# A change to a kernel

A Trainium2 kernel in raw Bass for eight cores. Each change is traced through the code before it is run; then its result is given, and at the end why.

## The inputs

The reference program's inputs, by name, type and shape, before any split over the cores:

~~~text
x: float32 [4, 512, 512]
ctx_2048: float32 [4, 512, 512]
L0_attn_Wq: float32 [512, 512]
L0_attn_bq: float32 [512]
L0_attn_Wk: float32 [512, 512]
L0_attn_bk: float32 [512]
L0_attn_Wv: float32 [512, 512]
L0_attn_bv: float32 [512]
L0_attn_Wo: float32 [512, 512]
L0_attn_bo: float32 [512]
L0_ffn_gate_w: float32 [2816, 512]
L0_ffn_down_w: float32 [512, 1408]
L0_ffn_gate_norm_w: float32 [512]
L0_ffn_down_norm_w: float32 [1408]
L1_attn_W_qkv: float32 [512, 6144]
L1_attn_conv_w: float32 [6144, 1, 4]
L1_attn_W_z: float32 [512, 2048]
L1_attn_W_b: float32 [512, 16]
L1_attn_W_a: float32 [512, 16]
L1_attn_dt_bias: float32 [16]
L1_attn_A_log: float32 [16]
L1_attn_norm_weight: float32 [128]
L1_attn_W_out: float32 [2048, 512]
L1_xattn_Wh: float32 [4, 128, 128]
L1_xattn_wg_w: float32 [512, 512]
L1_xattn_wo_w: float32 [512, 512]
L1_xattn_gn_gamma: float32 [512]
L1_xattn_gn_beta: float32 [512]
L1_ffn_Wc: float32 [1024, 512]
L1_ffn_temperature: float32 []
L1_ffn_genes: float32 [1024, 64]
L1_ffn_Wd: float32 [512, 64]
L1_ffn_Wu: float32 [512, 64]
L1_ffn_norm_w: float32 [512]
L1_ffn_scale: float32 []
~~~

## The kernel

This version passes the check below. Parts that the changes do not touch are left out, as marked.

~~~python
from contextlib import ExitStack
import numpy as np
import concourse.bass as bass
from concourse import mybir
F32 = mybir.dt.float32
BF16 = mybir.dt.bfloat16
ALU = mybir.AluOpType
ACT = mybir.ActivationFunctionType
AX = mybir.AxisListType
P = 128
CORES = 8
B, SEQ, D = 4, 512, 512
OWN = SEQ // CORES
# ... lines 14 to 16 left out
TILES = B * TPB
ROUND = 1.5 * 2.0 ** 23
FIRST_LEVEL = 5
(C_IDENT, C_AFTER, C_UPTO, C_NOTYET, C_HEADS, C_ONES) = range(6)
# ... lines 21 to 23 left out
class Steps:
    def __init__(self, sem, names):
        self.sem, self.names, self.last = sem, list(names), -1
        assert len(set(self.names)) == len(self.names)
    def start(self):
        return self.sem, len(self.names)
    def step(self, name):
        self.last = (self.last + 1) % len(self.names)
        assert self.names[self.last] == name, (self.names[self.last], name)
        return self.sem, 1
    def now(self, i, name):
        return self.sem, max(i * len(self.names) + len(self.names) + self.names.index(name) + 1, 1)
    def before(self, i, name):
        return self.now(i - 1, name)
def each(name, n):
    return [f"{name}{i}" for i in range(n)]
def wide(ap, n):
    return ap.unsqueeze(2).to_broadcast([ap.shape[0], ap.shape[1], n])
def linear_attention(nc, A, x_tok, squares, columns, psum):
    FIRST_BANK = 6
    with ExitStack() as ctx:
        def sb(name, shape, dt=F32):
            return ctx.enter_context(nc.sbuf_tensor("la_" + name, shape, dt))
# ... lines 47 to 50 left out
        x_t = [sb(f"x_t{d}", [P, KT, SEQ]) for d in range(2)]
        q_t, q_relu = sb("q_t", [P, KT, SEQ]), sb("q_relu", [P, KT, SEQ])
        k_lin, k_tok, v_tok = sb("k_lin", [P, TPB, D]), sb("k_tok", [P, TPB, D]), sb("v_tok", [P, TPB, KT, P + 1])
# ... lines 54 to 58 left out
        def sem(name):
            return ctx.enter_context(nc.semaphore("la_" + name))
        rows_in, x_t_in = sem("rows_in"), [sem(f"x_t_in{d}") for d in range(2)]
# ... lines 62 to 75 left out
        def _(sp):
# ... lines 77 to 89 left out
        def _(pe):
# ... lines 91 to 156 left out
        def _(act):
# ... lines 158 to 194 left out
        def _(pool):
# ... lines 196 to 211 left out
        def _(dve):
# ... lines 213 to 255 left out
def fetch_ternary(engine, A, raw, raw_in):
    for n in range(raw.shape[1]):
        src = A["gate_t"][n * P:(n + 1) * P, :] if n < KT else A["down_pieces"][n - KT]
        engine.dma_start(raw[:, n, :], src).then_inc(raw_in[n], 16)
def cross_attention(nc, A, x_tok, squares, columns, psum, raw, raw_in, w_tern, w_mean, inv_rms):
    G = P // 64
    with ExitStack() as ctx:
        def sb(name, shape, dt=F32):
            return ctx.enter_context(nc.sbuf_tensor("xa_" + name, shape, dt))
# ... lines 265 to 270 left out
        ident = squares[:, C_IDENT, :]
        groups = [(j, g) for j in range(KT) for g in range(G)]
        def sem(name):
            return ctx.enter_context(nc.semaphore("xa_" + name))
# ... lines 275 to 278 left out
        pe_turn = Steps(sem("pe_turn"), [f"turn{j}{g}" for j, g in groups])
# ... lines 280 to 287 left out
        _, N, WIDTH = w_tern.shape
# ... lines 289 to 298 left out
        def has(t):
            return 0 <= t < TILES
# ... lines 301 to 303 left out
        def _(sp):
# ... lines 305 to 312 left out
        def _(pool):
# ... lines 314 to 320 left out
            def add(t):
                pool.wait_ge(*scaled_did.now(t, "did"))
                pool.wait_ge(*mixed_did.now(t, "did"))
                pool.tensor_tensor(x_tok[:, t, :], x_tok[:, t, :], mixed[:, :], ALU.add).then_inc(*res_did.step("did"))
# ... lines 325 to 331 left out
        def _(pe):
            for e in (scored, pe_turn, pe_mix, pe_tern):
                pe.sem_inc(*e.start())
            def scores(t, j):
# ... lines 336 to 403 left out
        def _(act):
# ... lines 405 to 477 left out
        def _(dve):
# ... lines 479 to 501 left out
                dve.tensor_tensor(mixed[:, :], mix_bank[:, :], spread[:, :], ALU.mult).then_inc(*mixed_did.step("did"))
# ... lines 503 to 577 left out
def ternary_ffn(nc, A, x_tok, squares, columns, psum, w_tern, w_mean, inv_rms):
    INTER = A["down_t"].shape[0]
    IT = INTER // P
    CHUNK = INTER // 4
    S = 2
    with ExitStack() as ctx:
        def sb(name, shape, dt=F32):
            return ctx.enter_context(nc.sbuf_tensor("tf_" + name, shape, dt))
        gate_norm, down_norm = sb("gate_norm", [P, D]), sb("down_norm", [P, INTER])
        ident, live = sb("ident", [P, P], BF16), sb("live", [P, TILES])
        xn, xq = [sb(f"xn{s}", [P, D]) for s in range(S)], [sb(f"xq{s}", [P, D], BF16) for s in range(S)]
        xq_t = [sb(f"xq_t{s}", [P, KT, P], BF16) for s in range(S)]
        tanh = [sb(f"tanh{k}", [P, CHUNK]) for k in range(2)]
# ... lines 591 to 604 left out
        def sem(name):
            return ctx.enter_context(nc.semaphore("tf_" + name))
        norms_in, ident_ready, std_did, rstd_did, shift_did = (sem(n) for n in ("norms_in", "ident_ready", "std_did", "rstd_did", "shift_did"))
        PAIRS = TILES // S
# ... lines 609 to 617 left out
        dve_input, dve_gate, dve_output = (Steps(sem(n), names) for n, names in (
# ... lines 619 to 625 left out
        def has(i):
            return 0 <= i < PAIRS
        @block.sync
        def _(sp):
# ... lines 630 to 633 left out
        def _(pool):
# ... lines 635 to 662 left out
        def _(pe):
# ... lines 664 to 724 left out
        def _(act):
# ... lines 726 to 812 left out
        def _(dve):
# ... lines 814 to 863 left out
            def sums(i, s):
# ... lines 865 to 908 left out
            for t in range(DVE_TILES):
                dve.tensor_scalar(x_tok[:, t, :], x_tok[:, t, :], all_moments[:, t, 0:1], rstd[:, t:t + 1],
                                  ALU.subtract, ALU.mult)
def delta_attention(nc, A, x_tok, x_own, squares, columns, psum, later):
    H, C, S, TAPS, HP = 16, TPB, 2, 4, P // 2
    PAIRS = H * B // S
    Q, K, V, Z = range(4)
    HALO = OWN + TAPS - 1
    Z0 = 2 ** FIRST_LEVEL
    NB = P // Z0
# ... lines 919 to 924 stand in the diff
        x_t = outer.enter_context(nc.sbuf_tensor("da_x_t", [P, KT, B, SEQ], F32))
        sum_q = outer.enter_context(nc.sbuf_tensor("da_sum_q", [P, OWN_TILES, H], F32))
# ... lines 927 to 932 left out
        with ExitStack() as ctx:
            def sb(name, shape, dt=F32):
                return ctx.enter_context(nc.sbuf_tensor("da_" + name, shape, dt))
            def sem(name):
                return ctx.enter_context(nc.semaphore("da_" + name))
            def two(name, shape, dt=F32):
                return [sb(f"{name}{s}", shape, dt) for s in range(S)]
            ident = squares[:, C_IDENT, :]
            dt_bias, neg_a = sb("dt_bias", [P, H]), sb("neg_a", [P, H])
            taps = sb("taps", [P, H, 3 * TAPS])
# ... lines 943 to 949 stand in the diff
            v_feat, half_tanh = two("v_feat", [P, SEQ]), two("half_tanh", [P, SEQ])
            sums, eps_sums, inv_sums = (sb(n, [P, S, C]) for n in ("sums", "eps_sums", "inv_sums"))
# ... lines 952 to 958 stand in the diff
                                         .rearrange("p (c h) -> p c h", h=H) for n in range(4))
            w_ba = v_tok[3][:, 0, 0, :].rearrange("p (c n) -> p c n", c=KT)
            ba_rows = v_tok[3][:, 1, :, :].rearrange("p c n -> p (c n)")
            blocks_in, blocks_inv = (sb(n, [BLOCKS, Z0, Z0]) for n in ("blocks_in", "blocks_inv"))
            outer_product = sb("outer_product", [BLOCKS, Z0 * Z0 // 4])
            p_t = [sb(f"p_t{d}", [P, S, OWN]) for d in range(2)]
            rest, delta, state, rhs = (two(n, [P, P]) for n in ("rest", "delta", "state", "rhs"))
            o_state = sb("o_state", [P, P])
            conv_q, square_q = sb("conv_q", [P, B, OWN]), sb("square_q", [P, B, OWN])
            q_own = [sb(f"q_own{d}", [P, B, OWN]) for d in range(HEADS)]
            z_gate = [sb(f"z_gate{d}", [P, OWN_TILES, P]) for d in range(HEADS)]
            project_bank, turn_bank = psum[0:2], psum[2]
            invert_bank, scan_bank, side_bank = psum[3:5], psum[5:7], psum[7]
            first, second = ([bank[:, n * P:(n + 1) * P] for bank in scan_bank] for n in range(2))
            within, recalled, scores = (side_bank[:, n * P:(n + 1) * P] for n in range(3))
# ... lines 974 to 988 stand in the diff
            pe_out = Steps(sem("pe_out"), ["out"])
            pe_query = Steps(sem("pe_query"), ["q", "z", "norms"])
            act_project = staged("act", "project", ["tap_k", "tanh_k", "tap_v", "tanh_v"])
            act_turn = staged("act", "turn", ["k_tok", "sums", "v_tok"])
            act_root = Steps(sem("act_root"), ["root"])
            act_invert = staged("act", "invert", ["yt5", "yt6"])
            act_side = Steps(sem("act_side"), each("decay", S))
# ... lines 996 to 1002 left out
            dve_invert = staged("dve", "invert", ["t5", "u5", "u_left", "u_right", "u_decay"])
            dve_scores = Steps(sem("dve_scores"), ["p_t"])
# ... lines 1005 to 1012 stand in the diff
            grams_out, u_in = ([sem(f"{n}{d}") for d in range(2)] for n in ("grams_out", "u_in"))
            block = ctx.enter_context(nc.Block())
            def blocks(ap):
                return ap.rearrange("p (c n) -> p c n", n=P)
# ... lines 1017 to 1019 left out
            def has(i):
                return 0 <= i < PAIRS
            def at(i, s):
                return i // 2, i % 2 * 2 + s
            def chunks_of(i, s, ap):
                h, b = at(i, s)
                return ap[:, b * C:(b + 1) * C, h]
            def chunk_of(i, s, c, ap):
                h, b = at(i, s)
                return ap[:, b * C + c, h:h + 1]
            def own_rows(s):
                return slice(s * OWN, (s + 1) * OWN)
            def keys(i, s, c):
                return k_feat[i % KEYS][:, s, c * P:(c + 1) * P]
            def inverse(i, s):
                return u_both[i % 2][:, s]
            def n_t(i, s):
                return n_both[i % GRAMS][:, s]
            def gain(i, s, c, which):
                return scales[:, i % SCALES, s, which, c:c + 1]
            @block.sync
            def _(sp):
                sp.dma_start(w_ba, A["w_ba"].rearrange("(c p) n -> p c n", p=P)).then_inc(once_in, 16)
                sp.dma_start(dt_bias[:, :], A["dt_bias"].partition_broadcast(P)).then_inc(once_in, 16)
                sp.dma_start(neg_a[:, :], A["a_log"].partition_broadcast(P)).then_inc(once_in, 16)
                sp.dma_start(taps[:, :, :], A["conv"].rearrange("p (h k) -> p h k", h=H)).then_inc(once_in, 16)
                sp.dma_start(norm_col[:, :], A["norm_col"]).then_inc(once_in, 16)
                for b in range(B):
                    sp.dma_start(x_own[own_rows(b % S), b // S, :], x_tok[P - OWN:P, b * C + C - 1, :]).then_inc(own_in, 16)
                def weights_of(h):
                    if h >= 2:
                        sp.wait_ge(*pe_project[1].now(2 * (h - 2) + 1, "v"))
# ... lines 1052 to 1057 stand in the diff
                def grams_of(i):
                    for s in range(S):
                        sp.wait_ge(*dve_turn[s].now(i, "n_t"))
# ... lines 1061 to 1078 left out
                def inverse_of(i):
                    for s in range(S):
                        sp.wait_ge(*pe_scan[s].now(i - 2, "w3"))
                    if i < 2:
                        sp.wait_ge(*pool_pre.now(0, f"zero{i}"))
                    for n in range(NB):
                        sp.dma_start(diagonal(u_both[i % 2], n), inverses[i % 2, n].rearrange("q r n -> r q n")).then_inc(u_in[i % 2], 16)
                for h in range(2):
                    weights_of(h)
                sp.wait_ge(*act_pre.now(0, "decay"))
# ... lines 1089 to 1100 stand in the diff
                        blocks_of(it // 2)
                    if it % 2 == 1 and has(it - 2):
                        inverse_of(it - 2)
                sp.wait_ge(*pe_project[1].now(PAIRS - 1, "v"))
                sp.wait_ge(*pe_query.now(H - 1, "z"))
# ... lines 1106 to 1112 stand in the diff
                    if n >= 8:
                        pe.wait_ge(*(dve_pre if n % 2 else act_pre).now(0, f"x_t{n - 8}"))
                    for j in range(C):
                        mm = pe.transpose(psum[n % 8][:, j * P:(j + 1) * P], x_tok[:, b * C + j, c * P:(c + 1) * P], ident)
                    mm.then_inc(*pe_pre.step(f"x_t{n}"))
                pe.wait_ge(*act_pre.now(0, f"x_t{TILES - 2}"))
                pe.wait_ge(*dve_pre.now(0, f"x_t{TILES - 1}"))
                def gates_and_decays():
# ... lines 1121 to 1127 left out
                    for c in range(C):
                        mm = pe.transpose(psum[7][:, c * P:(c + 1) * P], ba_rows[:, c * P:(c + 1) * P], ident)
                    mm.then_inc(*pe_pre.step("turn_ba"))
                def decay_sums():
                    pe.wait_ge(*dve_pre.now(0, "g_log"))
                    for out, which in ((psum[4][:, 0:TILES * H], C_UPTO), (psum[4][:, TILES * H:2 * TILES * H], C_AFTER),
                                       (psum[5][:, 0:TILES * H], C_ONES)):
# ... lines 1135 to 1141 stand in the diff
                        if c == 0 and n == 0:
                            pe.wait_ge(w_in[h % 2], 16 * (h // 2 + 1))
                            pe.wait_ge(*dve_project[s].now(i - 1, "tap_v3"))
                            if s == 0:
                                pe.wait_ge(*(dve_query.now(i // 2, "tap3") if i % 2 else dve_query.now(i // 2 - 1, "z_gate")))
# ... lines 1147 to 1163 left out
                def turn_v(i, s):
                    pe.wait_ge(*dve_project[s].now(i, "silu_v"))
                    pe.wait_ge(*(act_turn[0].now(i, "v_tok") if s else dve_turn[1].now(i, "n_t")))
                    for c in range(C):
                        mm = pe.transpose(turn_bank[:, c * P:(c + 1) * P], v_feat[s][:, c * P:(c + 1) * P], ident)
                    mm.then_inc(*pe_turn[s].step("v"))
                def norms(h):
                    pe.wait_ge(*act_query.now(h, "square"))
                    for t in range(OWN_TILES):
# ... lines 1173 to 1191 stand in the diff
                        pe.wait_ge(*dve_turned.now(i, "t"))
                        pe.wait_ge(*dve_invert[s].now(i - 1, "u_decay"))
                    else:
                        pe.wait_ge(*dve_invert[s].now(i, "u5"))
                    for left, right in pairs_of(l):
                        for c in range(C):
                            mm = pe.matmul(out[right, c * z:(c + 1) * z], n_t(i, s)[left, c, right], t_[left, s, c, 0:z],
                                           start=True, stop=True)
                    mm.then_inc(*pe_invert[s].step(f"yt{l}"))
                def off_both(i, s, l):
# ... lines 1202 to 1204 left out
                    if l == 5:
                        _, right = pairs_of(l)[0]
                        for c in range(C):
                            pe.matmul(out[right, (C + c) * z:(C + c + 1) * z], u[right, c, right], y[s][right, c, :],
                                      start=True, stop=True)
                    for left, right in pairs_of(l):
                        for c in range(C):
                            mm = pe.matmul(out[left, C * HP + c * z:C * HP + (c + 1) * z], y[s][right, c, :],
# ... lines 1213 to 1219 stand in the diff
                        mm = pe.matmul(scores[:, own_rows(s)], keys(i, s, C - 1), q_own[h % HEADS][:, b, :], start=True, stop=True)
                    mm.then_inc(*pe_scores.step("qk"))
                def weigh(i, s, c):
                    if c:
                        pe.wait_ge(*dve_scan[s].now(i, f"rhs{c}"))
                    else:
                        pe.wait_ge(*dve_invert[s].now(i, "u_decay"))
                        pe.wait_ge(*act_turn[s].now(i, "v_tok"))
                        pe.wait_ge(*act_scan[s].now(i - 1, "delta"))
                    pe.matmul(second[s], inverse(i, s)[:, c, :], rhs[s][:, :] if c else v_tok[i % VALUES][:, s, 0, :],
                              start=True, stop=True).then_inc(*pe_scan[s].step(f"w{c}"))
                def grow(i, s, c):
                    pe.wait_ge(*act_scan[s].now(i, f"rest{c}"))
                    pe.matmul(first[s], k_tok[i % TOKENS][:, s, c, :], rest[s][:, :], start=True, stop=True) \
                        .then_inc(*pe_scan[s].step(f"grow{c}"))
                def recall(i, s, c):
                    pe.wait_ge(*dve_scan[s].now(i, f"state{c - 1}"))
# ... lines 1237 to 1245 stand in the diff
                        pe.matmul(within[own_rows(s), :], p_t[i % 2][:, s, :], delta[s][:, :], start=True, stop=True)
                        mm = pe.matmul(recalled[own_rows(s), :], q_own[h % HEADS][:, b, :], state[s][:, :], start=True, stop=True)
                    mm.then_inc(*pe_out.step("out"))
# ... lines 1249 to 1263 left out
                for it in range(PAIRS + SOLVED + 1):
# ... lines 1265 to 1272 left out
                    if it == SOLVED:
                        pe.wait_ge(own_in, 32 * B)
                    products(0, 0, 0, 1)
                    scan(r, weigh, 0)
                    products(0, 0, 2, 3)
# ... lines 1278 to 1292 stand in the diff
                    products(0, 1, 0, 1)
                    scan(r, recall, 2)
# ... lines 1295 to 1299 left out
                    scan(r, grow, 2)
                    scan(n, off_both, 5)
# ... lines 1302 to 1309 stand in the diff
                        gram(a, 1)
                    scan(n, off_left, 6)
                    if has(a):
                        if a % 2 == 0:
                            own_queries(a // 2)
                        else:
# ... lines 1316 to 1321 stand in the diff
                        norms(a // 2)
                    if has(n):
                        queries(n)
                    if has(a):
                        turn_v(a, 0)
            @block.scalar
# ... lines 1328 to 1335 stand in the diff
                def gates_and_decays():
                    act.wait_ge(once_in, 80)
                    act.activation(neg_a[:, :], neg_a[:, :], ACT.Exp).then_inc(*act_pre.step("neg_a"))
                    act.wait_ge(*pe_pre.now(0, "ba"))
                    act.activation(ba_rows, psum[6][:, :], ACT.Copy).then_inc(*act_pre.step("ba_rows"))
                    act.wait_ge(*pe_pre.now(0, "turn_ba"))
                    act.activation(gains[:, 0, :, :].rearrange("p (b c) h -> p b c h", b=B),
                                   psum[7][:, :].rearrange("p (c b n) -> p b c n", c=C, b=B)[:, :, :, 0:H],
                                   ACT.Tanh, scale=0.5).then_inc(*act_pre.step("tanh"))
                    act.wait_ge(*dve_pre.now(0, "g_in"))
                    act.activation(g_abs[:, :, :], g_in[:, :, :], ACT.Abs).then_inc(*act_pre.step("abs"))
                    act.wait_ge(*act_pre.now(0, "abs"))
                    act.activation(g_exp[:, :, :], g_abs[:, :, :], ACT.Exp, scale=-1.0).then_inc(*act_pre.step("exp"))
                    act.wait_ge(*act_pre.now(0, "exp"))
                    act.activation(g_abs[:, :, :], g_exp[:, :, :], ACT.Ln, bias=columns[:, V_ONE:V_ONE + 1]) \
# ... lines 1351 to 1360 stand in the diff
                    if n == 0:
                        act.wait_ge(*pe_scan[s].now(i - KEYS, "state_k3"))
                    else:
                        act.wait_ge(*pe_turn[s].now(i - 1, "v"))
                    act.activation(v_feat[s][:, :] if n else k_feat[i % KEYS][:, s, :], project_bank[s][:, :], ACT.Copy,
                                   scale=taps[:, h, (K + n) * TAPS + 3:(K + n) * TAPS + 4]).then_inc(*act_project[s].step(f"tap_{name}"))
                def tanh(i, s, n, name):
# ... lines 1368 to 1390 left out
                def turned_v(i, s):
                    act.wait_ge(*pe_turn[s].now(i, "v"))
                    act.wait_ge(*dve_scan[s].now(i - VALUES, "rhs3"))
                    act.wait_ge(*act_root.now(i, "root"))
                    for c in range(C):
                        did = act.activation(v_tok[i % VALUES][:, s, c, :], turn_bank[:, c * P:(c + 1) * P], ACT.Copy,
# ... lines 1397 to 1405 stand in the diff
                    for left, right in pairs_of(l):
                        did = act.activation(y[right, :, :], invert_bank[s][right, 0:C * z].rearrange("p (c n) -> p c n", n=z),
                                             ACT.Copy, scale=-1.0)
                    did.then_inc(*act_invert[s].step(f"yt{l}"))
                def weighted(i, s, c):
                    act.wait_ge(*pe_scan[s].now(i, f"w{c}"))
# ... lines 1412 to 1502 left out
                squared_output(PAIRS - 2)
                squared_output(PAIRS - 1)
            @block.gpsimd
            def _(pool):
                for e in (pool_pre, pool_solve, pool_output, pool_decay):
                    pool.sem_inc(*e.start())
# ... lines 1509 to 1520 stand in the diff
                    pool.memset(blocks_inv[:, :, :], 0.0).then_inc(*pool_solve.step("clear"))
                    pool.wait_ge(*pool_solve.now(h, "clear"))
# ... lines 1523 to 1552 left out
            def _(dve):
# ... lines 1554 to 1560 left out
                    dve.tensor_scalar(neg_a[:, :], neg_a[:, :], -1.0, None, ALU.mult).then_inc(*dve_pre.step("neg_a"))
# ... lines 1562 to 1583 left out
                def conv_taps(i, s, n, name):
                    h, _ = at(i, s)
# ... lines 1586 to 1600 left out
                    dve.tensor_copy(sum_q[:, :, h], norm_sums).then_inc(*dve_query.step("norms"))
# ... lines 1602 to 1629 left out
                def new(s, rows, at, z):
                    return invert_bank[s][rows, at:at + C * z].rearrange("p (c n) -> p c n", n=z)
                def double5(i, s):
                    z = Z0
                    dve.wait_ge(*pe_invert[s].now(i, "uu5"))
                    left, right = pairs_of(5)[0]
                    dve.tensor_copy(t_[right, s, :, left], new(s, right, C * z, z)).then_inc(*dve_invert[s].step("t5"))
                    for left, right in pairs_of(5):
                        did = dve.tensor_copy(inverse(i, s)[left, :, right], new(s, left, C * HP, z))
                    did.then_inc(*dve_invert[s].step("u5"))
                def decayed_left(i, s):
                    u = inverse(i, s)
                    dve.wait_ge(*dve_invert[s].now(i, "u5"))
                    dve.wait_ge(*act_side.now(i, f"decay{s}"))
                    dve.tensor_tensor(u[:, :, 0:HP], u[:, :, 0:HP], d_t[s][:, :, 0:HP], ALU.mult).then_inc(*dve_invert[s].step("u_left"))
                def double6(i, s):
                    u = inverse(i, s)
                    dve.wait_ge(*pe_invert[s].now(i, "uu6"))
                    left, right = pairs_of(6)[0]
                    dve.tensor_tensor(u[right, :, right], u[right, :, right], d_t[s][right, :, right], ALU.mult) \
                        .then_inc(*dve_invert[s].step("u_right"))
                    dve.tensor_tensor(u[left, :, right], new(s, left, C * HP, HP), d_t[s][left, :, right], ALU.mult) \
                        .then_inc(*dve_invert[s].step("u_decay"))
                def end_invert(i):
                    dve.wait_ge(*pe_scores.now(i, "qk"))
                    dve.wait_ge(*pe_out.now(i - 2, "out"))
                    dve.wait_ge(*act_output.now(i - 1, "o_state"))
                    dve.wait_ge(*act_side.now(i, "decay1"))
                    for s in range(S):
                        did = dve.tensor_tensor(p_t[i % 2][:, s, :], scores[:, own_rows(s)], d_t[s][:, C - 1, P - OWN:P], ALU.mult)
                    did.then_inc(*dve_scores.step("p_t"))
                def taps_q(h):
                    for k in (1, 2, 3):
                        dve.wait_ge(*(act_query.now(h, "tap") if k == 1 else dve_query.now(h, f"tap{k - 1}")))
                        dve.scalar_tensor_tensor(conv_q[:, :, :], query_bank[:, 0:B * HALO].rearrange("p (b n) -> p b n", b=B)
                                                 [:, :, 3 - k:HALO - k], taps[:, h, Q * TAPS + 3 - k:Q * TAPS + 4 - k],
                                                 conv_q[:, :, :], ALU.mult, ALU.add).then_inc(*dve_query.step(f"tap{k}"))
                def silu_q(h):
                    dve.wait_ge(*act_query.now(h, "tanh"))
# ... lines 1669 to 1740 left out
def delta_outputs(nc, A, x_own, gated, sum_o, sum_q, norm_col, w_out, w_out_in, squares, columns, psum, held):
    H, T = gated.shape[2], OWN_TILES
    with ExitStack() as ctx:
        def sb(name, shape, dt=F32):
            return ctx.enter_context(nc.sbuf_tensor("do_" + name, shape, dt))
        def sem(name):
            return ctx.enter_context(nc.semaphore("do_" + name))
# ... lines 1748 to 1758 left out
        def _(sp):
            held.fetch(sp, A)
        @block.tensor
        def _(pe):
# ... lines 1763 to 1777 left out
        def _(act):
# ... lines 1779 to 1794 left out
        def _(dve):
# ... lines 1796 to 1825 left out
class RetentionTables:
    def __init__(self, nc, ctx, A):
        def sb(name, shape):
            return ctx.enter_context(nc.sbuf_tensor("rt_" + name, shape, F32, side="right"))
# ... lines 1830 to 1835 left out
        def sem(name):
            return ctx.enter_context(nc.semaphore("rt_" + name))
# ... lines 1838 to 1840 left out
        for dst, src in ((self.w_h, A["wh"]), (self.w_h_t, A["wh_t"])):
# ... lines 1842 to 1849 left out
        for dst, src in ((self.w_gate, A["wg"]), (self.w_o, A["wo2"])):
            engine.dma_start(dst[:, :, :], src.rearrange("(c p) n -> p c n", p=P)).then_inc(self.rest_in, 16)
        for dst, src in ((self.gamma, A["gn_gamma"]), (self.beta, A["gn_beta"])):
            engine.dma_start(dst[:, :], src.partition_broadcast(P)).then_inc(self.rest_in, 16)
def retention(nc, A, x_own, squares, columns, psum, held, tables, inv_rms):
    H, T, S = D // P, OWN_TILES, B // OWN_TILES
    w_h, w_h_t, mask, ctx_t, ctx_tok = held.w_h, held.w_h_t, held.mask, held.ctx_t, held.ctx_tok
    w_gate, w_o, gamma, beta = held.w_gate, held.w_o, held.gamma, held.beta
    with ExitStack() as ctx:
        def sb(name, shape, dt=F32):
            return ctx.enter_context(nc.sbuf_tensor("rt_" + name, shape, dt))
        def sem(name):
            return ctx.enter_context(nc.semaphore("rt_" + name))
        x_t, q_t, q_back = sb("x_t", [P, KT, T * P]), sb("q_t", [P, H, T * P]), sb("q_back", [P, H, T * P])
# ... lines 1864 to 1867 left out
        ident = squares[:, C_IDENT, :]
        pe_x, act_x, dve_x = Steps(sem("pe_x"), each("turn", T)), Steps(sem("act_x"), ["turn0"]), Steps(sem("dve_x"), ["turn1"])
        pe_q, act_q, dve_q = Steps(sem("pe_q"), ["q0", "q1", "back0", "back1"]), Steps(sem("act_q"), ["q0", "back0"]), Steps(sem("dve_q"), ["q1", "back1"])
        pe_score, pe_mix, pe_out = (Steps(sem(n), ["did"]) for n in ("pe_score", "pe_mix", "pe_out"))
# ... lines 1872 to 1880 left out
        def _(sp):
            tables.fetch(sp, A)
        @block.tensor
        def _(pe):
# ... lines 1885 to 1903 left out
            def scores(h):
# ... lines 1905 to 1959 left out
        def _(act):
# ... lines 1961 to 1995 left out
        def _(dve):
# ... lines 1997 to 2044 left out
class GeneTables:
    def __init__(self, nc, ctx, A):
        def sb(name, shape):
            return ctx.enter_context(nc.sbuf_tensor("gt_" + name, shape, F32))
# ... lines 2049 to 2062 left out
def gene_ffn(nc, A, x_own, squares, columns, psum, tables, inv_rms):
    GENES, GD = A["genes"].shape
    ROUNDS, S = 4, OWN_TILES
    MARK = -3.0e38
    with ExitStack() as ctx:
        def sb(name, shape, dt=F32):
            return ctx.enter_context(nc.sbuf_tensor("gf_" + name, shape, dt))
        def sem(name):
            return ctx.enter_context(nc.semaphore("gf_" + name))
        def two(name, shape):
            return [sb(f"{name}{s}", shape) for s in range(S)]
        w_c, genes, w_down, w_up, norm, scalars = (tables.w_c, tables.genes, tables.w_down, tables.w_up, tables.norm, tables.scalars)
        w_c_in, weights_in, genes_in = tables.w_c_in, tables.weights_in, tables.genes_in
        xn, x_t = two("xn", [P, D]), two("x_t", [P, KT, P])
        logits, left, top = two("logits", [P, GENES]), two("left", [P, GENES]), two("top", [P, ROUNDS, 8])
# ... lines 2078 to 2082 left out
        ident = squares[:, C_IDENT, :]
# ... lines 2084 to 2099 left out
        def _(sp):
# ... lines 2101 to 2106 left out
        def _(pe):
# ... lines 2108 to 2147 left out
        def _(act):
# ... lines 2149 to 2181 left out
        def _(dve):
# ... lines 2183 to 2250 left out
def decoder(nc, A):
    with ExitStack() as ctx:
        def sb(name, shape, scope=ctx):
            return scope.enter_context(nc.sbuf_tensor(name, shape, F32))
        squares, columns = sb("squares", [P, N_SQUARES, P]), sb("columns", [P, N_COLUMNS])
        x_own = sb("x_own", [P, OWN_TILES, D])
        psum = [ctx.enter_context(nc.psum_tensor(f"bank{i}", [P, 512], F32)) for i in range(8)]
# ... lines 2258 to 2273 left out
def constants():
    i = np.arange(P)
    row, col = i[:, None], i[None, :]
    squares = np.zeros((P, N_SQUARES, P), np.float32)
# ... lines 2278 to 2288 left out
def by_core(core):
    order = window(core)
    decay = np.exp(-np.arange(SEQ, dtype=np.float32) / np.float32(SEQ)).astype(np.float32)[order]
# ... lines 2292 to 2300 left out
def window(core):
    end = (core + 1) * OWN
# ... lines 2303 to 2310 left out
def kernel(**inputs):
# ... lines 2312 to 2316 left out
    for core in range(CORES):
        own = {**by_core(core), **lay_out_window(inputs["x"], inputs["ctx_2048"], core)}
# ... lines 2319 to 2322 left out
def lay_out_window(x, ctx, core):
    end = (core + 1) * OWN
# ... lines 2325 to 2354 left out
~~~

## The check

Each version is built for the chip and then run in the instruction-level simulator with its race detector on. The run must end, and the outputs must be finite and agree with the reference within bounds. A version can fail by a data race, a semaphore race, a deadlock, NaN or inf, wrong values, a read of memory that it has not written, or a refusal by the build. The simulator fills memory that was never written with NaN and refuses most reads of bytes that still belong to an earlier tile.

## Change 1, to the kernel above

~~~diff
--- before.py
+++ after.py
@@ -919,6 +919,7 @@
     BLOCKS = S * NB * S * C
     grams = nc.dram_tensor("da_grams", (S, NB, S * C, Z0, Z0), F32, kind="Internal").ap()
     inverses = nc.dram_tensor("da_inverses", (S, NB, S * C, Z0, Z0), F32, kind="Internal").ap()
+    sums_dram = nc.dram_tensor("da_decay_sums", (TILES, H, P), F32, kind="Internal").ap()
     KEYS, TOKENS, VALUES, GRAMS, SCALES, HEADS = 5, 5, 4, 4, 8, 3
     SOLVED = 3
     with ExitStack() as outer:
@@ -943,7 +944,8 @@
             gains = sb("gains", [P, 2, TILES, H])
             g_log, neg_decay, decay_end = (sb(n, [P, TILES, H]) for n in ("g_log", "neg_decay", "decay_end"))
             own_decay = sb("own_decay", [P, OWN_TILES, H])
-            ident_b, notyet_b = sb("ident_b", [P, P], BF16), sb("notyet_b", [P, P], BF16)
+            cum, cum_rows = sb("cum", [P, TILES, H]), sb("cum_rows", [P, 2, P])
+            limit = sb("limit", [P, P])
             weights = two("weights", [P, KT, 4, P])
             k_feat = [sb(f"k_feat{d}", [P, S, SEQ]) for d in range(KEYS)]
             k_tok, v_tok = ([sb(f"{n}{d}", [P, S, C, P]) for d in range(deep)] for n, deep in (("k_tok", TOKENS), ("v_tok", VALUES)))
@@ -952,7 +954,8 @@
             root = [sb(f"root{d}", [P, S, C]) for d in range(2)]
             scales = sb("scales", [P, SCALES, S, 2, C])
             squared, squared_o = sb("squared", [P, C, P]), sb("squared_o", [P, P])
-            gm, d_t = two("gm", [P, C, P]), two("d_t", [P, C, P])
+            diff = [sb(f"diff{d}", [P, S, C, P]) for d in range(2)]
+            d_t = two("d_t", [P, C, P])
             t_, y32, y64 = sb("t", [P, S, C, HP]), two("y32", [P, C, Z0]), two("y64", [P, C, HP])
             u_both = [sb(f"u{d}", [P, S, C, P]) for d in range(2)]
             g_in, g_abs, g_exp, decay = (k_tok[3][:, n // 2, n % 2 * 2:n % 2 * 2 + 2, :].rearrange("p c n -> p (c n)")
@@ -974,15 +977,14 @@
             norm_sums = side_bank[:, 3 * P:3 * P + OWN_TILES]
             query_bank = project_bank[0]
             once_in, w_in = sem("once_in"), [sem(f"w_in{d}") for d in range(2)]
-            pe_pre = Steps(sem("pe_pre"), each("x_t", TILES) + ["ba", "turn_ba", "sums"])
-            act_pre = Steps(sem("act_pre"), ["ident_b", "notyet_b"] + each("x_t", TILES)[0::2] + ["neg_a", "ba_rows", "tanh", "abs", "exp", "log", "decay", "to_end", "end"])
+            pe_pre = Steps(sem("pe_pre"), each("x_t", TILES) + ["ba", "turn_ba", "sums", "turn_cum"])
+            act_pre = Steps(sem("act_pre"), each("x_t", TILES)[0::2] + ["neg_a", "ba_rows", "tanh", "abs", "exp", "log", "decay", "cum", "to_end", "end", "cum_rows"])
             dve_pre = Steps(sem("dve_pre"), each("x_t", TILES)[1::2] + ["own", "neg_a", "g_in", "beta", "g_sum", "g_log", "neg_decay", "beta_rest"])
-            own_in = sem("own_in")
+            own_in, rows_in = sem("own_in"), sem("rows_in")
             def staged(engine, stage, names):
                 return [Steps(sem(f"{engine}_{stage}{s}"), names) for s in range(S)]
             pe_project, pe_turn = staged("pe", "project", ["k", "v"]), staged("pe", "turn", ["k", "gram", "v"])
             pe_invert = staged("pe", "invert", ["yt5", "uu5", "yt6", "uu6"])
-            pe_side = Steps(sem("pe_side"), each("decay", S))
             pe_scores = Steps(sem("pe_scores"), ["qk"])
             pe_scan = staged("pe", "scan", ["w0", "grow0", "state_k1", "w1", "grow1", "state_k2", "w2", "grow2",
                                             "state_k3", "w3"])
@@ -1005,8 +1007,8 @@
             dve_output = Steps(sem("dve_output"), ["o"])
             dve_scan = staged("dve", "scan", ["state0", "rhs1", "state1", "rhs2", "state2", "rhs3"])
             dve_query = Steps(sem("dve_query"), ["tap1", "tap2", "tap3", "silu", "z_gate", "norms"])
-            pool_decay = Steps(sem("pool_decay"), each("gm", S))
-            pool_pre = Steps(sem("pool_pre"), ["zero0", "zero1", "zero_t"])
+            pool_decay = Steps(sem("pool_decay"), each("diff", S))
+            pool_pre = Steps(sem("pool_pre"), ["zero0", "zero1", "zero_t", "limit"])
             pool_output = Steps(sem("pool_output"), ["gated"])
             pool_solve = Steps(sem("pool_solve"), ["clear", "eye"] + [f"{n}{j}" for j in range(Z0 - 1, 0, -1) for n in ("outer", "row")])
             blocks_in_did, inverses_out = sem("blocks_in_did"), sem("inverses_out")
@@ -1052,6 +1054,12 @@
                         sp.wait_ge(*pe_query.now(h - 2, "z"))
                     sp.dma_start(weights[h % 2][:, :, :, :].rearrange("p c j n -> p (c j n)"), A["qkvz"][h]) \
                         .then_inc(w_in[h % 2], 16)
+                def rows_of(i):
+                    h, b = at(i, 0)
+                    sp.wait_ge(*act_side.now(i - 2, "decay1"))
+                    sp.wait_ge(rows_in, 32 + 16 * i)
+                    sp.dma_start(diff[i % 2][:, :, :, :].rearrange("p s c n -> p (s c) n"),
+                                 sums_dram[b * C:(b + S) * C, h, :].partition_broadcast(P)).then_inc(rows_in, 16)
                 def diagonal(ap, n):
                     some = slice(n * Z0, (n + 1) * Z0)
                     return ap[some, :, :, some].rearrange("p s c n -> p (s c) n")
@@ -1089,12 +1097,18 @@
                 for b in range(B):
                     sp.dma_start(own_decay[own_rows(b % S), b // S, :], decay[P - OWN:P, b * C + C - 1, :]) \
                         .then_inc(own_in, 16)
+                sp.wait_ge(*act_pre.now(0, "cum_rows"))
+                for n in range(2):
+                    sp.dma_start(sums_dram[n * TILES // 2:(n + 1) * TILES // 2, :, :].rearrange("t h p -> (t h) p"), cum_rows[:, n, :]) \
+                        .then_inc(rows_in, 16)
                 for it in range(PAIRS + 2):
                     if it % 2 == 0 and 2 <= it // 2 + 1 < H:
                         weights_of(it // 2 + 1)
                     if it % 2 == 1 and has(it - 3):
                         inverses_of(it // 2 - 1)
                         inverse_of(it - 3)
+                    if has(it - 1):
+                        rows_of(it - 1)
                     if has(it):
                         grams_of(it)
                     if it % 2 == 1 and has(it):
@@ -1106,7 +1120,7 @@
                 sp.dma_start(w_out, A["w_out"].rearrange("(h p) n -> p h n", p=P)).then_inc(w_out_in, 16)
             @block.tensor
             def _(pe):
-                for e in (pe_pre, *pe_project, *pe_turn, *pe_invert, pe_side, pe_scores, *pe_scan, pe_out, pe_query):
+                for e in (pe_pre, *pe_project, *pe_turn, *pe_invert, pe_scores, *pe_scan, pe_out, pe_query):
                     pe.sem_inc(*e.start())
                 for n in range(TILES):
                     b, c = divmod(n, KT)
@@ -1135,7 +1149,12 @@
                         mm = pe.matmul(out, squares[:, which, :], g_log[:, :, :].rearrange("p c h -> p (c h)"),
                                        start=True, stop=True)
                     mm.then_inc(*pe_pre.step("sums"))
-                pe.wait_ge(*act_pre.now(0, "notyet_b"))
+                def turn_sums():
+                    pe.wait_ge(*act_pre.now(0, "end"))
+                    for n in range(2):
+                        mm = pe.transpose(psum[5][:, n * P:(n + 1) * P],
+                                          cum[:, n * TILES // 2:(n + 1) * TILES // 2, :].rearrange("p c h -> p (c h)"), ident)
+                    mm.then_inc(*pe_pre.step("turn_cum"))
                 def project(i, s, n, steps):
                     h, b = at(i, s)
                     for c in steps:
@@ -1173,19 +1192,6 @@
                         mm = pe.matmul(norm_sums[:, t:t + 1], square_q[:, t * S:(t + 1) * S, :].rearrange("p b n -> p (b n)"),
                                        squares[:, C_ONES, 0:1], start=True, stop=True)
                     mm.then_inc(*pe_query.step("norms"))
-                def decays(i, s):
-                    pe.wait_ge(*pool_decay.now(i, f"gm{s}"))
-                    if s:
-                        pe.wait_ge(*act_side.now(i, "decay0"))
-                    else:
-                        pe.wait_ge(*act_side.now(i - 1, "decay1"))
-                        pe.wait_ge(*dve_output.now(i - 2, "o"))
-                        pe.wait_ge(*dve_scores.now(i - 1, "p_t"))
-                        pe.wait_ge(*dve_query.now(min((i + SOLVED) // 2, H) - 1, "norms"))
-                    pe.matmul(side_bank[:, :], squares[:, C_AFTER, :], gm[s][:, :, :].rearrange("p c n -> p (c n)"),
-                              start=True, stop=False)
-                    pe.matmul(side_bank[:, C * P - OWN:C * P], ident_b[:, :], notyet_b[:, P - OWN:P], start=False, stop=True) \
-                        .then_inc(*pe_side.step(f"decay{s}"))
                 def off_left(i, s, l):
                     out, z = invert_bank[s], 2 ** l
                     if l == 5:
@@ -1213,7 +1219,6 @@
                                            u[right, c, right], start=True, stop=True)
                     mm.then_inc(*pe_invert[s].step(f"uu{l}"))
                 def queries(i):
-                    pe.wait_ge(*act_side.now(i, "decay1"))
                     pe.wait_ge(*dve_query.now(i // 2, "silu"))
                     for s in range(S):
                         h, b = at(i, s)
@@ -1237,9 +1242,7 @@
                     pe.matmul(first[s], keys(i, s, c), state[s][:, :], start=True, stop=True) \
                         .then_inc(*pe_scan[s].step(f"state_k{c}"))
                 def outputs(i):
-                    pe.wait_ge(*act_side.now(min(i + 1, PAIRS - 1), "decay1"))
                     pe.wait_ge(*dve_scores.now(i, "p_t"))
-                    pe.wait_ge(*dve_output.now(i - 1, "o"))
                     for s in range(S):
                         h, b = at(i, s)
                         pe.wait_ge(*act_scan[s].now(i, "delta"))
@@ -1278,15 +1281,14 @@
                     scan(r, grow, 0)
                     if it == 0:
                         decay_sums()
-                        pe.wait_ge(*act_pre.now(0, "end"))
+                        turn_sums()
+                        pe.wait_ge(*act_pre.now(0, "cum_rows"))
                     products(1, 0, 0, 1)
                     scan(r, recall, 1)
                     products(1, 0, 2, 3)
                     scan(r, weigh, 1)
                     if has(a - 1):
                         turn_v(a - 1, 1)
-                    if has(n):
-                        decays(n, 0)
                     scan(r, grow, 1)
                     if has(a):
                         turn_k(a, 0)
@@ -1302,8 +1304,6 @@
                     if has(a):
                         turn_k(a, 1)
                     scan(r, recall, 3)
-                    if has(n):
-                        decays(n, 1)
                     products(1, 1, 0, 1)
                     scan(r, weigh, 3)
                     if has(a):
@@ -1316,6 +1316,9 @@
                             own_gates(a // 2)
                     scan(n, off_both, 6)
                     products(1, 1, 2, 3)
+                    pe.wait_ge(*dve_output.now(r - 1, "o"))
+                    pe.wait_ge(*dve_scores.now(min(n, PAIRS) - 1, "p_t"))
+                    pe.wait_ge(*dve_query.now(min(it // 2, H) - 1, "norms"))
                     if has(r):
                         outputs(r)
                     if has(a) and a % 2 == 1:
@@ -1328,8 +1331,6 @@
             def _(act):
                 for e in (act_pre, *act_project, *act_turn, act_root, *act_invert, act_side, *act_scan, act_query, act_output, act_squared):
                     act.sem_inc(*e.start())
-                act.activation(ident_b[:, :], squares[:, C_IDENT, :], ACT.Copy).then_inc(*act_pre.step("ident_b"))
-                act.activation(notyet_b[:, :], squares[:, C_NOTYET, :], ACT.Copy).then_inc(*act_pre.step("notyet_b"))
                 for n in range(0, TILES, 2):
                     act.wait_ge(*pe_pre.now(0, f"x_t{n}"))
                     act.activation(x_t[:, n % KT, n // KT, :], psum[n % 8][:, :], ACT.Copy).then_inc(*act_pre.step(f"x_t{n}"))
@@ -1351,10 +1352,13 @@
                         .then_inc(*act_pre.step("log"))
                 def decay_sums():
                     act.wait_ge(*pe_pre.now(0, "sums"))
-                    for dst, src, name in ((decay[:, :, :], psum[4][:, 0:TILES * H], "decay"),
-                                           (gains[:, 1, :, :], psum[4][:, TILES * H:2 * TILES * H], "to_end"),
-                                           (decay_end[:, :, :], psum[5][:, 0:TILES * H], "end")):
-                        act.activation(dst.rearrange("p c h -> p (c h)"), src, ACT.Exp).then_inc(*act_pre.step(name))
+                    for dst, src, func, name in ((decay[:, :, :], psum[4][:, 0:TILES * H], ACT.Exp, "decay"),
+                                                 (cum[:, :, :], psum[4][:, 0:TILES * H], ACT.Copy, "cum"),
+                                                 (gains[:, 1, :, :], psum[4][:, TILES * H:2 * TILES * H], ACT.Exp, "to_end"),
+                                                 (decay_end[:, :, :], psum[5][:, 0:TILES * H], ACT.Exp, "end")):
+                        act.activation(dst.rearrange("p c h -> p (c h)"), src, func).then_inc(*act_pre.step(name))
+                    act.wait_ge(*pe_pre.now(0, "turn_cum"))
+                    act.activation(cum_rows[:, :, :].rearrange("p n t -> p (n t)"), psum[5][:, 0:2 * P], ACT.Copy).then_inc(*act_pre.step("cum_rows"))
                 def tap(i, s, n, name):
                     h, _ = at(i, s)
                     act.wait_ge(*pe_project[s].now(i, name))
@@ -1397,9 +1401,9 @@
                                              scale=root[i % 2][:, s, c:c + 1])
                     did.then_inc(*act_turn[s].step("v_tok"))
                 def expo(i, s):
-                    act.wait_ge(*pe_side.now(i, f"decay{s}"))
+                    act.wait_ge(*pool_decay.now(i, f"diff{s}"))
                     act.wait_ge(*dve_scores.now(i - 1, "p_t"))
-                    act.activation(d_t[s][:, :, :], blocks(side_bank[:, :]), ACT.Exp).then_inc(*act_side.step(f"decay{s}"))
+                    act.activation(d_t[s][:, :, :], diff[i % 2][:, s], ACT.Exp).then_inc(*act_side.step(f"decay{s}"))
                 def off_left(i, s, l):
                     act.wait_ge(*pe_invert[s].now(i, f"yt{l}"))
                     z, y = 2 ** l, (y32 if l == 5 else y64)[s]
@@ -1509,12 +1513,19 @@
                 for d in range(2):
                     pool.memset(u_both[d][:, :, :, :], 0.0).then_inc(*pool_pre.step(f"zero{d}"))
                 pool.memset(t_[:, :, :, :], 0.0).then_inc(*pool_pre.step("zero_t"))
+                pool.memset(limit[:, 0:P - OWN], 0.0)
+                pool.tensor_copy(limit[:, P - OWN:P], squares[:, C_NOTYET, P - OWN:P]).then_inc(*pool_pre.step("limit"))
                 pool.wait_ge(*dve_pre.now(0, "g_log"))
                 def decays(i):
+                    h, _ = at(i, 0)
+                    pool.wait_ge(rows_in, 32 + 16 * (i + 1))
+                    pool.wait_ge(*pool_pre.now(0, "limit"))
                     for s in range(S):
-                        pool.wait_ge(*pe_side.now(i - 1, f"decay{s}"))
-                        pool.tensor_tensor(gm[s][:, :, :], squares[:, C_UPTO, :].unsqueeze(1).to_broadcast([P, C, P]),
-                                           wide(chunks_of(i, s, g_log), P), ALU.mult).then_inc(*pool_decay.step(f"gm{s}"))
+                        for c in range(C - 1):
+                            pool.tensor_scalar(diff[i % 2][:, s, c, :], diff[i % 2][:, s, c, :], chunk_of(i, s, c, cum), 0.0,
+                                               ALU.subtract, ALU.min)
+                        pool.scalar_tensor_tensor(diff[i % 2][:, s, C - 1, :], diff[i % 2][:, s, C - 1, :], chunk_of(i, s, C - 1, cum),
+                                                  limit[:, :], ALU.subtract, ALU.min).then_inc(*pool_decay.step(f"diff{s}"))
                 def solve(h):
                     if h:
                         pool.wait_ge(inverses_out, 16 * h)
~~~

### Trace

1. The diff, in order.
   - DRAM `sums_dram` (16, 16, 128).
   - SBUF: `cum`, `cum_rows`, `limit` and two `diff` arrive; `gm`, `ident_b`, `notyet_b` go.
   - Semaphores: `turn_cum` in `pe_pre`; `cum`, `cum_rows` in `act_pre` with two names gone; `rows_in` added; `pe_side` gone; `pool_decay` renamed; `limit` in `pool_pre`.
   - SP: `rows_of(i)`, two stores to DRAM.
   - PE: `turn_sums`; `decays` gone with its waits; waits leave `queries` and `outputs`; three waits come before `outputs`.
   - ACT: `cum` and `cum_rows` copies; `expo` reads `diff`.
   - Pool: fills `limit`; `decays` becomes subtract and min.

2. Does the new arithmetic equal the old?
   - Old: `C_AFTER` times `C_UPTO` times g sums g over k > p, k <= n. That is cum[n]-cum[p] for n >= p and 0 for n < p.
   - New: `ALU.subtract, ALU.min` with 0.0. g_log is a log decay, so cum falls with n. For n >= p the difference is <= 0 and stays; for n < p it is >= 0 and becomes 0.
   - In the last 64 columns of chunk 3 the old code added `notyet` through an identity. The new min takes `limit`: 0 leaves the difference, and a large negative number wins. The names and the old use imply those two values; the table's lines are left out.
   - The forms agree up to fp32 rounding.

3. Indices. TILES = 16, H = 16, C = 4.
   - `cum[:, 0:8, :]` and `cum[:, 8:16, :]` are 128 columns each, turned into `psum[5]` columns 0:128 and 128:256, one bank.
   - Row (t h) of half n goes to `sums_dram[n*8:(n+1)*8]`.
   - `rows_of(0)`: h=0, b=0, tiles 0:8. `rows_of(1)`: tiles 8:16. `rows_of(31)`: h=15, tiles 8:16. Destination (s c) is 8 rows of 128.
   - `chunk_of(i, s, c, cum)` takes tile b*4+c, the same tile. Shapes match.

4. Is the preamble ordered?
   - `end` reads `psum[5]` 0:256. `turn_sums` waits for `end`, the fourth ACT step after `sums`, so `cum` is complete.
   - ACT waits for `turn_cum` and copies, while PE waits for `cum_rows` before going on. PE issues the transposes without needing later ACT work, so no cycle exists.
   - The `act_pre` names follow the issue order decay, cum, to_end, end, cum_rows. The removed names stood first and `now` recomputes every count.
   - `act.activation(... ACT.Copy)` from PSUM into SBUF fp32 is legal.

5. Can `rows_in` be met by the wrong increments?
   - The two stores give 32. `rows_of(0)` waits for 32, both in full.
   - `rows_of(i)` waits for 32+16i, everything before it, so one load is in flight. Pool's 32+16(i+1) needs that load whole: 48 at i=0, 64 at i=1, 544 at i=31.
   - The Trainium skill's DMA page warns of two DMAs in flight sharing a semaphore; here only the two stores overlap, and no wait separates them.

6. Reuse of `diff[i % 2]`: `rows_of(i)` waits for `act_side.now(i - 2, "decay1")`.
   - For i=0, -4+2+1+1=0 becomes 1, met by the start of 2. For i=2 it needs 4, both expos of pair 0.
   - Pool's writes precede those expos through `pool_decay`. This closes.

7. Pool increments only on the scalar_tensor_tensor. Can ACT see chunks 0..2 unfinished?
   - The skill's GPSIMD page says core k owns 16 partitions and starts N+1 after its share of N, and completion needs all cores. Each core has thus finished its share of earlier instructions when the last completes.
   - Each core reads only its own partitions, so its warning about other cores' bytes does not bite. `limit`'s memset and copy touch separate columns, and `limit` is waited for.
   - All Pool operands are SBUF. Whether the builder takes scalar_tensor_tensor on Pool is not shown by printed lines.

8. Which iteration are a, n and r? Their definitions are left out.
   - The old `(i + SOLVED) // 2` gives n = it-3, and the loop length gives r = it-4. The old norms wait at it=4 asked for norms(1), issued at a=3, so a = it.

9. Do the new PE waits deadlock?
   - it=0: norms index -1 gives 6, met by the start of 6. Scores and output counts clamp to 1.
   - it=2: norms(0), issued at it=1. it=3: index 0 again, while norms(1) is issued later in it=3. it=4: index 1.
   - Last, it=35: scores min(32,32)-1=31, p_t(31); output r-1=30; norms 15. All have earlier producers.
   - In steady state each wait sat earlier in the old iteration, so none is stricter.

10. Side bank without `decays`: who collides?
   - In the main loop, reads of bank 7 are scores (p_t), within and recalled (o, o_state), and norm_sums.
   - Before `outputs(r)` PE waits for o(r-1), p_t(n-1) and the last norms. `end_invert` waits for `act_output.now(i - 1, "o_state")`, so p_t(n-1) also covers o_state(r-1).
   - Norms and `queries(n)` follow in the same burst, as before. Readers after that burst are gated by lines the diff leaves alone; the removed `decay1` waits ordered ACT's former read of this bank.

11. `d_t`: `expo` still waits for `dve_scores.now(i - 1, "p_t")`, and DVE still waits for `act_side` before reading.

12. Does SP's order close a cycle?
   - `rows_of(i)` stands at SP it=i+1, and its expo is in iteration i+3. Its own wait, expo(i-2), is in iteration i+1.
   - Before it at odd it stand `inverses_of(it // 2 - 1)` and `inverse_of(it - 3)`. For i=2 that is solve(0), needing w3 of pair -2.
   - Could Pool place decays(2) before solve(0)? Pool's loop is left out, but old decays(1) waited for PE's decay1(0), which followed `off_both` on inverse(0). solve(0) therefore already preceded decays(1).
   - In general solve(h) precedes decays(2h+1), and rows_of(2h+2) needs only solve(h). The last, rows_of(31), is at it=32 < 34.

13. Space: added 8192+1024+1024+512, removed 4096+512, net 6144 bytes per partition. The total cannot be formed, since left-out lines hold buffers and aliases. This is an open risk.

14. Weighing: the riskiest new access is the broadcast load into `diff`, closed by `act_side.now(i - 2, "decay1")` and the full count of `rows_in`. The side bank is closed by the three waits before `outputs`. No fault follows from the printed lines; what remains is space and Pool's operand rules. The forecast is a pass.

Verdict before the run: it passes the check (chance of passing: 80 in 100).

### Result

The version was refused by the build.

~~~text
AssertionError: ran out of SBUF while allocating tensor da_z_gate0 (dt.float32[128, 2, 128]); need 1024B, have 352B (base=228992, top=229344)
  line 2320, in build_program: decoder(nc, A)
  line 2281, in decoder: held = delta_attention(nc, A, x_tok, x_own, squares, columns, psum, ctx)
  line 972, in delta_attention: z_gate = [sb(f"z_gate{d}", [P, OWN_TILES, P]) for d in range(HEADS)]
  line 936, in sb: return ctx.enter_context(nc.sbuf_tensor("da_" + name, shape, dt))
~~~

## Trying a fix

Step 13 left this total open. Its net growth of 6144 bytes per partition leaves 352B where `da_z_gate0` needs 1024B (base=228992, top=229344). The comprehension makes HEADS = 3 such tensors, so 3072 - 352 = 2720 bytes are short. The two 4096-byte `diff` buffers set it off. `d_t` repeats 4096 bytes of them: exponentiating in place frees those. `rows_of` must then outwait `p_t`, the last printed reader.

~~~diff
--- before.py
+++ after.py
@@ -956,5 +956,4 @@
             squared, squared_o = sb("squared", [P, C, P]), sb("squared_o", [P, P])
             diff = [sb(f"diff{d}", [P, S, C, P]) for d in range(2)]
-            d_t = two("d_t", [P, C, P])
             t_, y32, y64 = sb("t", [P, S, C, HP]), two("y32", [P, C, Z0]), two("y64", [P, C, HP])
             u_both = [sb(f"u{d}", [P, S, C, P]) for d in range(2)]
@@ -1038,4 +1037,6 @@
             def n_t(i, s):
                 return n_both[i % GRAMS][:, s]
+            def d_t(i, s):
+                return diff[i % 2][:, s]
             def gain(i, s, c, which):
                 return scales[:, i % SCALES, s, which, c:c + 1]
@@ -1057,5 +1058,5 @@
                 def rows_of(i):
                     h, b = at(i, 0)
-                    sp.wait_ge(*act_side.now(i - 2, "decay1"))
+                    sp.wait_ge(*dve_scores.now(i - 2, "p_t"))
                     sp.wait_ge(rows_in, 32 + 16 * i)
                     sp.dma_start(diff[i % 2][:, :, :, :].rearrange("p s c n -> p (s c) n"),
@@ -1108,6 +1109,6 @@
                         inverses_of(it // 2 - 1)
                         inverse_of(it - 3)
-                    if has(it - 1):
-                        rows_of(it - 1)
+                    if has(it - 2):
+                        rows_of(it - 2)
                     if has(it):
                         grams_of(it)
@@ -1404,5 +1405,5 @@
                     act.wait_ge(*pool_decay.now(i, f"diff{s}"))
                     act.wait_ge(*dve_scores.now(i - 1, "p_t"))
-                    act.activation(d_t[s][:, :, :], diff[i % 2][:, s], ACT.Exp).then_inc(*act_side.step(f"decay{s}"))
+                    act.activation(d_t(i, s), d_t(i, s), ACT.Exp).then_inc(*act_side.step(f"decay{s}"))
                 def off_left(i, s, l):
                     act.wait_ge(*pe_invert[s].now(i, f"yt{l}"))
@@ -1653,12 +1654,12 @@
                     dve.wait_ge(*dve_invert[s].now(i, "u5"))
                     dve.wait_ge(*act_side.now(i, f"decay{s}"))
-                    dve.tensor_tensor(u[:, :, 0:HP], u[:, :, 0:HP], d_t[s][:, :, 0:HP], ALU.mult).then_inc(*dve_invert[s].step("u_left"))
+                    dve.tensor_tensor(u[:, :, 0:HP], u[:, :, 0:HP], d_t(i, s)[:, :, 0:HP], ALU.mult).then_inc(*dve_invert[s].step("u_left"))
                 def double6(i, s):
                     u = inverse(i, s)
                     dve.wait_ge(*pe_invert[s].now(i, "uu6"))
                     left, right = pairs_of(6)[0]
-                    dve.tensor_tensor(u[right, :, right], u[right, :, right], d_t[s][right, :, right], ALU.mult) \
+                    dve.tensor_tensor(u[right, :, right], u[right, :, right], d_t(i, s)[right, :, right], ALU.mult) \
                         .then_inc(*dve_invert[s].step("u_right"))
-                    dve.tensor_tensor(u[left, :, right], new(s, left, C * HP, HP), d_t[s][left, :, right], ALU.mult) \
+                    dve.tensor_tensor(u[left, :, right], new(s, left, C * HP, HP), d_t(i, s)[left, :, right], ALU.mult) \
                         .then_inc(*dve_invert[s].step("u_decay"))
                 def end_invert(i):
@@ -1668,5 +1669,5 @@
                     dve.wait_ge(*act_side.now(i, "decay1"))
                     for s in range(S):
-                        did = dve.tensor_tensor(p_t[i % 2][:, s, :], scores[:, own_rows(s)], d_t[s][:, C - 1, P - OWN:P], ALU.mult)
+                        did = dve.tensor_tensor(p_t[i % 2][:, s, :], scores[:, own_rows(s)], d_t(i, s)[:, C - 1, P - OWN:P], ALU.mult)
                     did.then_inc(*dve_scores.step("p_t"))
                 def taps_q(h):
~~~

Freeing 4096 bytes covers the missing 2720 and leaves 1376. `rows_of(i)` moves to SP iteration i+2, behind `inverse_of(i-1)`, so its wait for `p_t(i-2)` should close no cycle. Pool's old `decays(i)` already depended on `p_t(i-2)` through `pe_side`. Remaining risks are an unprinted use of `d_t`, an unprinted allocation, Pool's acceptance of `scalar_tensor_tensor`, and orders in left-out loops. A pass is more likely than not. Chance of passing: 69 in 100.

The patched version was refused by the build.

~~~text
ValueError: I-17420: Engine Pool is invalid for TensorScalarPtr instruction. Must be DVE. A scalar_tensor_tensor runs only on the Vector engine (DVE), and the compiler refuses the program. Use nc.vector.scalar_tensor_tensor
  line 2282, in decoder: held = delta_attention(nc, A, x_tok, x_own, squares, columns, psum, ctx)
  line 1510, in delta_attention: @block.gpsimd
  line 1557, in _: decays(2 * h)
  line 1528, in decays: pool.scalar_tensor_tensor(diff[i % 2][:, s, C - 1, :], diff[i % 2][:, s, C - 1, :], chunk_of(i, s, C - 1, cum),
~~~

### A second try, on top of the first

The first fault is gone: allocation passed `z_gate`, and a fault it hid now shows. `decays(2 * h)` reached line 1528, where `pool.scalar_tensor_tensor` is refused because that form runs only on DVE. Change 1 set this off by fusing the subtraction of `cum` and the minimum with `limit` into one Pool instruction. The three Pool `tensor_scalar` calls for chunks 0 to 2 precede it and were accepted. A repair can give chunk 3 the same value through forms that Pool takes: `tensor_scalar` for the subtraction and the cap at 0.0, then `tensor_tensor` adding `C_NOTYET` to the last OWN columns, as the removed matmul did. The second instruction reads the first one's output, so it needs a counted step and a wait. `limit` then has no reader and goes.

~~~diff
--- before.py
+++ after.py
@@ -946,5 +946,4 @@
             own_decay = sb("own_decay", [P, OWN_TILES, H])
             cum, cum_rows = sb("cum", [P, TILES, H]), sb("cum_rows", [P, 2, P])
-            limit = sb("limit", [P, P])
             weights = two("weights", [P, KT, 4, P])
             k_feat = [sb(f"k_feat{d}", [P, S, SEQ]) for d in range(KEYS)]
@@ -1007,6 +1006,6 @@
             dve_scan = staged("dve", "scan", ["state0", "rhs1", "state1", "rhs2", "state2", "rhs3"])
             dve_query = Steps(sem("dve_query"), ["tap1", "tap2", "tap3", "silu", "z_gate", "norms"])
-            pool_decay = Steps(sem("pool_decay"), each("diff", S))
-            pool_pre = Steps(sem("pool_pre"), ["zero0", "zero1", "zero_t", "limit"])
+            pool_decay = Steps(sem("pool_decay"), [f"{n}{s}" for s in range(S) for n in ("capped", "diff")])
+            pool_pre = Steps(sem("pool_pre"), ["zero0", "zero1", "zero_t"])
             pool_output = Steps(sem("pool_output"), ["gated"])
             pool_solve = Steps(sem("pool_solve"), ["clear", "eye"] + [f"{n}{j}" for j in range(Z0 - 1, 0, -1) for n in ("outer", "row")])
@@ -1515,17 +1514,16 @@
                     pool.memset(u_both[d][:, :, :, :], 0.0).then_inc(*pool_pre.step(f"zero{d}"))
                 pool.memset(t_[:, :, :, :], 0.0).then_inc(*pool_pre.step("zero_t"))
-                pool.memset(limit[:, 0:P - OWN], 0.0)
-                pool.tensor_copy(limit[:, P - OWN:P], squares[:, C_NOTYET, P - OWN:P]).then_inc(*pool_pre.step("limit"))
                 pool.wait_ge(*dve_pre.now(0, "g_log"))
                 def decays(i):
                     h, _ = at(i, 0)
                     pool.wait_ge(rows_in, 32 + 16 * (i + 1))
-                    pool.wait_ge(*pool_pre.now(0, "limit"))
                     for s in range(S):
-                        for c in range(C - 1):
-                            pool.tensor_scalar(diff[i % 2][:, s, c, :], diff[i % 2][:, s, c, :], chunk_of(i, s, c, cum), 0.0,
-                                               ALU.subtract, ALU.min)
-                        pool.scalar_tensor_tensor(diff[i % 2][:, s, C - 1, :], diff[i % 2][:, s, C - 1, :], chunk_of(i, s, C - 1, cum),
-                                                  limit[:, :], ALU.subtract, ALU.min).then_inc(*pool_decay.step(f"diff{s}"))
+                        for c in range(C):
+                            did = pool.tensor_scalar(diff[i % 2][:, s, c, :], diff[i % 2][:, s, c, :], chunk_of(i, s, c, cum), 0.0,
+                                                     ALU.subtract, ALU.min)
+                        did.then_inc(*pool_decay.step(f"capped{s}"))
+                        pool.wait_ge(*pool_decay.now(i, f"capped{s}"))
+                        own = diff[i % 2][:, s, C - 1, P - OWN:P]
+                        pool.tensor_tensor(own, own, squares[:, C_NOTYET, P - OWN:P], ALU.add).then_inc(*pool_decay.step(f"diff{s}"))
                 def solve(h):
                     if h:
~~~

Both Pool forms are printed elsewhere or were accepted before the refused line, so this refusal should go. Capping first and adding a zero or large negative entry matches the old exponent. `pool_decay` now counts four steps per pair; `Steps` recomputes ACT's waits and the start. `limit` returns 512 bytes. The run itself is untested: orders in left-out loops and an unprinted `d_t` use on a later engine remain the main risks. Chance of passing: 72 in 100.

The patched version passed the check.

The run confirms the space cure and Pool's `tensor_scalar` and `tensor_tensor` forms; it was simulated, not run on a chip. Both refusals are cured. The moved load was not tested alone, and both the table behind "zero or large negative entry" and the Pool loop that places `decays` among the solves are left out. The second try says that the `tensor_tensor` needs a wait for `capped`. Each core works on its own partitions in both instructions, and no run left that wait out, so none shows whether it is needed. The fused instruction, `limit` and one SP iteration of lead for the load are given up. `expo` keeps a wait for `p_t(i - 1)` that `diff[i % 2]` no longer needs.

## Why change 1 failed

Space is decided by the allocator's top, whatever total the Trainium skill's SBUF page gives. Before the change the declarations up to `z_gate` ended at 225920, with 3424 bytes free, and that margin let the kernel build. Change 1 adds 6144, so they would end at 232064, 2720 bytes past the top. The patched version ends at 227456, with 1888 free. The second rule belongs to the engines: `scalar_tensor_tensor` is a Vector instruction, and the builder refuses it on Pool.

On a chip. The build refuses this version, so no program exists and nothing reaches a chip.

The trace in hindsight. Step 13 has the right growth but says "The total cannot be formed" and leaves an open risk that step 14 outweighs. The conclusion in step 14, "The forecast is a pass", is false.

A close total can be inferred, though not proved, from the declarations and uses. `w_out` and `gated` are taken as views of storage already counted, because adding them would put the old kernel, which builds, over the limit. The declarations printed in `delta_attention`, `z_gate` included, come to 175392 bytes. `squares` with its six named constants adds 3072 and `x_own` 4096. `x_tok` is indexed by 16 tiles of 512 fp32, 32768. The four buffers of `[S, C, P]` behind the uses of `n_both[i % GRAMS][:, s]` are likewise taken as views of storage already counted. The sum is 215328, already above the about 208 KiB that the SBUF page gives as usable. The old kernel by the same count is 209184, which fits.

The aliases `g_in` to `decay` in `k_tok[3]` and `w_ba` in `v_tok[3]` also suggested that space was short.

Step 7 left open whether the builder takes `scalar_tensor_tensor` on Pool, and step 14 counted "Pool's operand rules" as a remaining risk. The first try's run settled that: it does not. So change 1 held two faults, and both lay in points that the trace had left open. The ordering in steps 6, 11 and 12 was not run as change 1 wrote it, since the patched version moves `rows_of`, changes its wait and takes the exponential in place. The PE waits of steps 9 and 10 were run as change 1 wrote them.

To carry over. When a change adds several KiB of SBUF to a kernel that already aliases scratch buffers, add up every live tensor, taking missing shapes from their uses, before leaving space as an open risk. Weigh an instruction form that no printed line issues on that engine as a second such risk.
